# A change to a kernel

A Trainium2 kernel in raw Bass. Each change is traced through the code before it is run; then its result is given, and at the end why.

## The inputs

From the reference program:

~~~python
kernel_name = 'mk_adaln_attn_ffn_d1_seqx_r2_ef2d9a'
~~~

The reference program's inputs, by name, type and shape:

~~~text
x: float32 [2, 2048, 512]
itok_B_0_63: int32 [2]
itok_B_0_8: int32 [2]
L0_cond_W: float32 [64, 512, 512]
L0_cond_b: float32 [64, 512]
L0_attn_w_qkv: float32 [1536, 512]
L0_attn_w_out: float32 [512, 512]
L0_attn_alibi_slopes: float32 [16]
L0_cond2_W1: float32 [10, 512, 128]
L0_cond2_b1: float32 [10, 128]
L0_cond2_W2: float32 [10, 128, 512]
L0_cond2_b2: float32 [10, 512]
L0_cond2_gamma: float32 [10, 512]
L0_cond2_beta: float32 [10, 512]
L0_ffn_weight_int8: int8 [512, 512]
L0_ffn_weight_scale: float32 [512, 1]
L0_ffn_bias: float32 [512]
~~~

## The kernel

This version passes the check below. Parts that the changes do not touch are left out, as marked.

~~~python
from contextlib import ExitStack
import numpy as np
import concourse.bass as bass
from concourse import mybir
ALU = mybir.AluOpType
ACT = mybir.ActivationFunctionType
AX = mybir.AxisListType
F32 = mybir.dt.float32
F32R = mybir.dt.float32r
BF16 = mybir.dt.bfloat16
I32 = mybir.dt.int32
RMAX = bass.bass_isa.ReduceOp.max
P = 128
HG = 4
CH = 512
TT = CH // P
SLOTS = 2
BANKS = 2
EVAC = 2
NORMED = 3
ON_ACT = ("rt", "a", "zt")
STAGED = 3
YRING = 4
GRING = 8
NUM_LAG = 2
LAG = 6
REGROUP = 1
INVERT = 2
ROWS = 3
NORM = 6
MAGIC = 12582912.0
UNSEEN = -1e12
SOFT_EPS = 4e-6
LN_EPS = 1e-5
SCALE_EPS = 1e-5
QMAX = 127.0
class Piece:
    def __init__(self, head, kb, q0, width, bank, at):
        self.head, self.kb, self.q0, self.width, self.bank, self.at = head, kb, q0, width, bank, at
class Job:
    def __init__(self, name, parts, after=(), start=0, end=0, lag=EVAC):
        self.name, self.parts, self.after, self.start, self.end, self.lag = name, parts, after, start, end, lag
        self.at = None
        self.index = None
        self.needs = None
def number(jobs):
    i = 0
    for job in jobs:
        if job.parts:
            job.index = i
            i += 1
        job.needs = max([a.index + 1 for a in job.after if a.parts], default=None)
    return jobs
def cond_jobs(j, start=0, end=0):
    xt = Job(("xt", j), [0.45], (), start, end)
    return [xt, Job(("h", j), [0.86] * 4, (xt,), start, end)]
def after_jobs(j, start=0, end=0, late=0, evac=EVAC, normed=NORMED):
    o = Job(("o", j), [0.86] * 4, (), start, end)
    rt = Job(("rt", j), [0.45], (o,), start, late, evac)
    b2 = Job(("b2", j), [], (rt,), start, late, 0)
    a = Job(("a", j), [0.86], (rt,), start, late, evac)
    w2 = Job(("w2", j), [0.86], (a, b2), start, late, evac)
    norm = Job(("norm", j), [], (w2,), start, late, 0)
    zt = Job(("zt", j), [0.45], (norm,), start, late, normed)
    return [o, rt, b2, a, w2, norm, zt]
def woven(jobs_of, tiles, n=2):
    return number([job for j in tiles[::n] for step in zip(*[jobs_of(j + i) for i in range(n)]) for job in step])
def ranks(items):
    n, r = {"dve": 0, "act": 0, "norm": 0}, []
    for job in items:
        eng = "act" if job.name[0] in ON_ACT else "norm" if job.name[0] == "n" else "dve"
        n[eng] += 1
        r.append((eng, n[eng]))
    return r, n
class Group:
    def __init__(self, n_chunks, others, has_next, opens=False, slack=0.0, tight=False, apart=()):
        self.pairs, self.chunk, self.units, self.first, self.last = [], [], [], [], []
        self.first_unit, self.last_unit = [], []
        def unit(c, *pairs):
            self.units.append([len(self.pairs) + i for i in range(len(pairs))])
            self.pairs += pairs
            self.chunk += [c] * len(pairs)
        def both(c, *blocks):
            return [[Piece(2 * p + i, kb, q0, CH - q0, i, sum(CH - q for _, q in blocks[:n]))
                     for i in range(2) for n, (kb, q0) in enumerate(blocks)] for p in range(HG // 2)]
        for c in range(n_chunks):
            self.first.append(len(self.pairs))
# ... lines 88 to 92 left out
            unit(c, *both(c, (d + 1, P), (d + 3, 3 * P)))
            unit(c, [Piece(h, d + 2, 2 * P, CH - 2 * P, h // 2, h % 2 * 2 * P) for h in range(HG)])
            self.last.append(len(self.pairs) - 1)
            self.last_unit.append(len(self.units) - 1)
# ... lines 97 to 123 left out
        tracks += [[job for job in others if job.name[1] == j] for j in apart] + [projections, norms]
        self.events, current, part, left, order = [], None, 0, 0.0, []
        n_pairs, n_units = len(self.pairs), len(self.units)
        product_at = {}
# ... lines 128 to 131 left out
        for k in range(n_pairs):
            self.events.append(("qk", k))
            left = max(-1.0, min(left, 0.5)) + 0.9 + slack
            while True:
                if current is None:
# ... lines 137 to 140 left out
                    t = min(ready, key=lambda t: t[0].end)
                    if t[0].parts and left < 0.5 * t[0].parts[0] and t[0].end > k:
                        break
                    full = [job for job in order if job.parts][-BANKS:]
                    if not tight and t[0].parts and t[0].end > k and len(full) == BANKS and full[0].at + 2 > k:
                        break
                    current, part = t.pop(0), 0
                if current.parts:
                    if left < 0.5 * current.parts[part] and current.end > k:
                        break
                    self.events.append(("part", current, part))
                    left -= current.parts[part]
                    part += 1
                if part == len(current.parts):
                    self.events.append(("item" if current.parts else "step", current))
                    order.append(current)
                    current.at, current = k, None
            if k in product_at:
                self.events.append(("pv", product_at[k]))
        assert not any(tracks) and current is None
        number(order)
        self.items = [job for job in order if job.parts]
        self.operands = [job.name for job in self.items if job.name[0] in ("q", "k")]
        self.ranks, self.evacs = ranks(self.items)
    def item(self, *name):
        return [job.name for job in self.items].index(name)
def adaln_attn_ffn(nc, x, ids_cond, ids_lang, cond_w, cond_b, w_qkv, w_out, slopes, W1, b1, W2, b2,
                   gamma, beta, w8, w8_scale, bias, out):
    B, T, C = x.shape
    NH = slopes.shape[0]
    D = C // NH
    A = W1.shape[2]
    KC = C // P
    NG = NH // HG
    NC = T // CH
    KB = T // P
    assert D * HG == P and NG == KC and A == P and NC == 4 and B == 2
    SCALE = float(np.float32(1.0) / np.sqrt(np.float32(D)))
    plain = Group(NC, [], True)
    first = plain.first + [len(plain.pairs)]
    UNITS, PAIRS = len(plain.units), len(plain.pairs)
    opening = Group(NC, [job for j in range(TT, KB)
                         for job in cond_jobs(j, first[j // TT - 1], first[j // TT] - (12 if j >= 2 * TT else 5))], True, True, 1.5)
    def made_early(tiles, until):
        return [job for j in tiles for job in cond_jobs(j, 4, until)]
    spare_a = Group(NC, made_early(range(0, 6), PAIRS - 4), True, slack=0.5)
    spare_b = Group(NC, made_early(range(6, 12), PAIRS - 4), True, slack=0.5)
    closing = Group(NC, made_early(range(12, KB), first[3] - 1), True, slack=0.5)
    def done_late(tiles, start):
        return [job for j in tiles for job in after_jobs(j, start, PAIRS - 4, PAIRS - 2)]
    joining = Group(NC, done_late(range(0, 5), 8), True, slack=0.7)
    late_a = Group(NC, done_late(range(5, 11), 1), True, slack=0.7)
    late_b = Group(NC, done_late(range(11, KB), 1), True, slack=0.7)
    LATE = (joining, late_a, late_b)
    DONE = KB - TT
    APART = DONE - 2
    ending = Group(NC, [job for j in range(DONE) for job in
                        after_jobs(j, first[j // TT + 1] + LAG + NORM, first[NC] - 9 + j - KB + TT, first[NC] - 1, 1, 2)], False, slack=1.0, tight=True,
                   apart=range(APART, DONE))
    TOTAL = B * NG * PAIRS
    SETUP = 3 * KC + 2 * KC
    PRO = SETUP + 2 * TT + 3
    NPROJ = 3 * HG + 1
    def runs(b):
        return list(enumerate((opening, spare_a, spare_b, closing) if b == 0 else (joining, late_a, late_b, ending)))
    def batch_of(g, name):
        return (0 if g is opening else 1) if name[0] in ("xt", "h") else (1 if g is ending else 0)
    starts, n = {}, (PRO, PRO, 0)
    for b in range(B):
        for hg, g in runs(b):
            starts[b, hg] = n
            n = tuple(v + w for v, w in zip(n, (len(g.items), g.evacs["dve"], g.evacs["act"])))
    REST, REST_DVE, REST_ACT = n
    PRO_JOBS = woven(cond_jobs, range(TT))
    columns = [after_jobs(j) for j in range(DONE, KB)]
    END_JOBS = number([column[s - i] for s in range(len(columns[0]) + TT) for i, column in reversed(list(enumerate(columns)))
                       if 0 <= s - i < len(column)])
    END_ITEMS = [job for job in END_JOBS if job.parts]
    END_RANKS, END_EVACS = ranks(END_ITEMS)
    PLACES = 2 + KB - APART
    def place(b, j):
        return (2 + j - APART, 0) if b == B - 1 and j >= APART else (j % 2, (b * KB + j) // 2)
    def tiles_in(a):
        return 1 if a >= 2 else (B * KB - (KB - APART)) // 2
    def for_groups(body):
        for b in range(B):
            for hg, g in runs(b):
                body(b, hg, b * NG + hg, g, starts[b, hg])
    with ExitStack() as ctx:
        def sb(name, shape, dt=F32):
            return ctx.enter_context(nc.sbuf_tensor(name, shape, dt))
        def sem(name):
            return ctx.enter_context(nc.semaphore(name))
        hT = sb("hT", [P, KC, T])
        kst = sb("kst", [P, HG, T], F32R)
        qmv = sb("qmv", [P, 2, HG, CH], F32R)
        stage = sb("stage", [P, 2, CH], F32R)
        vv = sb("vv", [P, KB, P])
        wT = sb("wT", [P, 3, KC, P])
        oT = sb("oT", [P, NG, T])
        yb = sb("yb", [P, YRING, 2 * CH])
        gb = sb("gb", [P, GRING, 2 * CH])
        den = sb("den", [P, CH])
        rec = sb("rec", [P, HG * CH // P])
        rrow = sb("rrow", [HG, CH])
        area = sb("area", [P, 23 * 256])
        ident = sb("ident", [P, P])
        ones = sb("ones", [P, D])
        unseen = sb("unseen", [P, P])
        heads = unseen[0:HG, :]
        unseen16 = sb("unseen16", [P, P], BF16)
        ident16 = sb("ident16", [P, P], BF16)
        cbias = sb("cbias", [P, KC])
        b1c = sb("b1c", [P, 1])
        gam = sb("gam", [P, KC])
        bet = sb("bet", [P, KC])
        stats = sb("stats", [P, PLACES, 6])
        mv = sb("mv", [P, PLACES, 2])
        vare = sb("vare", [P, PLACES])
        half = sb("half", [P, PLACES])
        rstd = sb("rstd", [P, PLACES])
        shift = sb("shift", [P, PLACES])
        amax = sb("amax", [P, B * KB])
        am = sb("am", [P, 4])
        slp = sb("slp", [NH, 2])
        idt = sb("idt", [1, 4 * B], I32)
        sc = ctx.enter_context(nc.psum_tensor("sc", [P, SLOTS, 2, CH], F32))
        it = ctx.enter_context(nc.psum_tensor("it", [P, BANKS, CH], F32))
        ov = ctx.enter_context(nc.psum_tensor("ov", [P, CH], F32))
        dn = ctx.enter_context(nc.psum_tensor("dn", [P, CH], F32))
        qal = nc.dram_tensor("qal", [NH, 4, T], F32, kind="Internal").ap()
        kal = nc.dram_tensor("kal", [NH, 4, T], F32, kind="Internal").ap()
        wT_d = nc.dram_tensor("wT_d", [NG, P, 3, KC, P], F32, kind="Internal").ap()
        woT_d = nc.dram_tensor("woT_d", [P, KC, C], F32, kind="Internal").ap()
        w8T_d = nc.dram_tensor("w8T_d", [P, KC, C], BF16, kind="Internal").ap()
        rec_d = nc.dram_tensor("rec_d", [HG, CH], F32, kind="Internal").ap()
        z_d = nc.dram_tensor("z_d", [P, KC, T], F32, kind="Internal").ap()
        h_d = nc.dram_tensor("h_d", [P, KC, T], F32, kind="Internal").ap()
        o_d = nc.dram_tensor("o_d", [P, NG, T], F32, kind="Internal").ap()
        x1_d = nc.dram_tensor("x1_d", [KB, P, C], F32, kind="Internal").ap()
        s_ids = sem("s_ids")
        s_slp = sem("s_slp")
        s_raw = [sem(f"s_raw_{i}") for i in range(3)]
        s_w8f = sem("s_w8f")
        s_const = sem("s_const")
        s_chain = sem("s_chain")
        s_zero = sem("s_zero")
        s_al = sem("s_al")
        s_wst = sem("s_wst")
        s_wc = sem("s_wc")
        s_bw = sem("s_bw")
        s_x = [sem(f"s_x_{i}") for i in range(2)]
        s_res = [sem(f"s_res_{i}") for i in range(PLACES)]
        s_wt = sem("s_wt")
        s_hst = [sem(f"s_hst_{i}") for i in range(2)]
        s_hl = sem("s_hl")
        s_ost = sem("s_ost")
        s_otl = [sem(f"s_otl_{i}") for i in range(2)]
        s_item = sem("s_item")
        s_evac = sem("s_evac")
        s_evac_act = sem("s_evac_act")
        s_hi = sem("s_hi")
        s_op = sem("s_op")
        s_qk = sem("s_qk")
        s_s2 = sem("s_s2")
        s_y = sem("s_y")
        s_g = sem("s_g")
        s_y2 = sem("s_y2")
        s_g2 = sem("s_g2")
        s_num = sem("s_num")
        s_pv = sem("s_pv")
        s_out = sem("s_out")
        s_den = sem("s_den")
        s_rec = sem("s_rec")
        s_row = sem("s_row")
        s_norm = sem("s_norm")
        s_b2 = [sem(f"s_b2_{i}") for i in range(PLACES)]
        s_u = [sem(f"s_u_{i}") for i in range(PLACES)]
        s_rstd = [sem(f"s_rstd_{i}") for i in range(PLACES)]
        s_zst = [sem(f"s_zst_{i}") for i in range(PLACES)]
        s_xst = [sem(f"s_xst_{i}") for i in range(PLACES)]
        s_amax = sem("s_amax")
        s_amx = sem("s_amx")
        s_amr = sem("s_amr")
        s_e = sem("s_e")
        s_e0 = [sem(f"s_e0_{i}") for i in range(NC)]
        s_x1 = [sem(f"s_x1_{i}") for i in range(3)]
        s_br = sem("s_br")
        s_mx = sem("s_mx")
        s_last = sem("s_last")
        s_piece = sem("s_piece")
        s_q1 = sem("s_q1")
        s_q2 = sem("s_q2")
        s_bb = sem("s_bb")
        s_mm8 = sem("s_mm8")
        s_o1 = sem("s_o1")
        s_ad = sem("s_ad")
        s_ap = sem("s_ap")
        s_bd = sem("s_bd")
        s_st = sem("s_st")
        def views(*sizes):
            at, r = 0, []
            for n in sizes:
                r.append(area[:, at:at + n])
                at += n
            return r
        wc, xin, xT = views(KC * C, 2 * C, KC * 2 * P)
        woT, w1, w2, b2row, res, resT, hid = views(KC * C, KC * A, C, C, 2 * C, KC * 2 * P, 2 * P)
        wc, woT, w1 = (v.rearrange("p (k m) -> p k m", k=KC) for v in (wc, woT, w1))
        xin, res = (v.rearrange("p (t c) -> p t c", t=2) for v in (xin, res))
        xT, resT = (v.rearrange("p (t k n) -> p t k n", t=2, k=KC) for v in (xT, resT))
        hid = hid.rearrange("p (t n) -> p t n", t=2)
        hst = area[:, 8 * C:10 * C].rearrange("p (t k n) -> p t k n", t=2, k=KC)
        otl = oT[:, NG - 1, 0:2 * C].rearrange("p (t k n) -> p t k n", t=2, k=NG)
        ring_y = yb[:, :, :].rearrange("p a n -> p (a n)")
        ring_g = gb[:, :, :].rearrange("p a n -> p (a n)")
        late_h = [hT[:, k, DONE * P:KB * P] for k in range(KC)]
        res = [res[:, a] for a in range(2)] + late_h[0:2] + [ring_y[:, i * C:(i + 1) * C] for i in range(KB - DONE)]
        hid = [hid[:, a] for a in range(2)] + [stage[:, i, 0:P].bitcast(F32) for i in range(2)] + [area[:, 7 * C + i * P:7 * C + (i + 1) * P] for i in range(KB - DONE)]
        resT = [resT[:, a] for a in range(2)] + [h.rearrange("p (k n) -> p k n", k=KC) for h in late_h[2:4]] + [
                ring_y[:, (KB - DONE + i) * C:(KB - DONE + i + 1) * C].rearrange("p (k n) -> p k n", k=KC) for i in range(KB - DONE)]
        wqkv_raw = oT[:, 0:3, :].rearrange("p s (m c) -> p s m c", m=KC)
        woT_raw = oT[:, 3, :].rearrange("p (m c) -> p m c", m=KC)
        w8_f = hT[:, :, T - C:T]
        w8_raw = hT[:, :, CH:CH + 2 * C].bitcast(I32)
        woT_s = gb[:, 0:2, :].rearrange("p a n -> p (a n)").rearrange("p (m c) -> p m c", m=KC)
        wqT_s = gb[:, 2:8, :].rearrange("p a n -> p (a n)").rearrange("p (g s k n) -> p g s k n", g=NG, s=3, k=KC)
        w8T_s = area[:, 2 * KC * C:2 * KC * C + KC * C // 2].bitcast(BF16).rearrange("p (m c) -> p m c", m=KC)
        idx = yb[0:64, 0:2, :].rearrange("p a n -> p (a n)").bitcast(I32)
        z0 = kst[:, :, :].bitcast(F32)
        zq = yb[:, :, :].rearrange("p a n -> p (a n)").bitcast(BF16).rearrange("p (a k n) -> p a k n", a=4, k=KC)
        w8T = wT[:, :, :, :].rearrange("p s k n -> p (s k n)").bitcast(BF16)[:, 0:KC * C].rearrange("p (m c) -> p m c", m=KC)
        wsrow = vv[:, 0:4, :].rearrange("p t n -> p (t n)")
        spread = vv[:, 4, :]
        brow = wT[:, :, :, :].rearrange("p s k n -> p (s k n)")[:, KC * C // 2:KC * C // 2 + C]
        tmp = area[:, 0:4 * C].rearrange("p (a c) -> p a c", a=4)
        block = ctx.enter_context(nc.Block())
        x_t = x.rearrange("b (j p) d -> b j p d", p=P)
        out_t = out.rearrange("b (c t p) d -> b c p t d", p=P, t=TT)
        wq_t = w_qkv.rearrange("(s m p) c -> p s m c", s=3, p=P)
        def final(m):
            if m < KB:
                return oT[:, :, m * P:(m + 1) * P]
            return ring_g[:, (m - KB) * C:(m - KB + 1) * C].rearrange("p (k n) -> p k n", k=KC)
        SUMS = [0, 2 * ((TOTAL - sum(len(pairs) for pairs in plain.units[-3:])) % GRING), KB - TT, KB]
        ON_POOL = list(range(2 * TT)) + list(range(KB + 2 * TT, 2 * KB))
        ON_DVE = list(range(2 * TT, DONE)) + list(range(KB, KB + 2 * TT)) + list(range(DONE, KB))
        def loaded(m):
            return next(s_x1[i] for i in range(len(SUMS) - 1) if m - KB < SUMS[i + 1])
        def biased_by(m):
            return (s_bb, ON_POOL.index(m) + 1) if m in ON_POOL else (s_bd, ON_DVE.index(m) + 1)
        brow_k = brow.rearrange("p (k n) -> p k n", k=KC)
        def tmp_k(m):
            return tmp[:, m % 4, :].rearrange("p (k n) -> p k n", k=KC)
        def yview(n):
            return yb[:, n % YRING, :].rearrange("p (h n) -> p h n", h=2)
        def gview(n):
            return gb[:, n % GRING, :].rearrange("p (h n) -> p h n", h=2)
        def products_until(n):
            return n // PAIRS * UNITS + plain.unit_of[n % PAIRS] + 1
        def lagging(g, carry, lag):
            at = {}
            for c in range(NC):
                k = g.last[c] + LAG + lag
                if k < PAIRS or carry:
                    at.setdefault(k % PAIRS, []).append((c, k >= PAIRS))
            return at
        def end_bank(i):
            n = (i - REST) % (BANKS + 2 * SLOTS)
            return it[:, n] if n < BANKS else sc[:, (n - BANKS) // 2, (n - BANKS) % 2]
        def ops_before(g, G):
            return 2 if g is opening else 2 * NC * G + 4
        def zs_before(b, j):
            order = [job.name[1] for g in ((ending,) if b == B - 1 else LATE) for job in g.items if job.name[0] == "zt"]
            n = KB * b
            return n + (order.index(j - 2) + 1 if j >= 2 else 0)
        @block.sync
        def _(sp):
            def load_x(b, j):
                sp.dma_start(xin[:, j % 2], x_t[b, j]).then_inc(s_x[j % 2], 16)
            def load_res(b, j):
                a, _ = place(b, j)
                sp.dma_start(res[a], x_t[b, j]).then_inc(s_res[a], 16)
            def operand(which, c, hg):
                dst, al = (qmv[:, c % 2].bitcast(F32), qal) if which == 0 else (kst[:, :, c * CH:(c + 1) * CH].bitcast(F32), kal)
                for h in range(HG):
                    src = [stage[h * D:(h + 1) * D, part, :].bitcast(F32) for part in range(2)]
                    for group, part in ((1, 0), (2, which), (3, 1 - which)):
                        sp.dma_start(dst[group * D:(group + 1) * D, h, :], src[part]).then_inc(s_op, 16)
                sp.dma_start(dst[0:4], al[bass.ds(hg * HG, HG), :, c * CH:(c + 1) * CH]
                             .rearrange("h r n -> r h n")).then_inc(s_op, 16)
            def load_made(c):
                chunk = slice(c * CH, (c + 1) * CH)
                sp.dma_start(hT[:, :, chunk], h_d[:, :, chunk]).then_inc(s_hl, 16)
            def keep_outputs(c):
                sp.wait_ge(s_norm, (NG - 1) * NC + c + 1)
                chunk = slice(c * CH, (c + 1) * CH)
                sp.dma_start(o_d[:, :, chunk], oT[:, :, chunk]).then_inc(s_ost, 16)
            def load_outputs(j):
                sp.wait_ge(s_ost, 16 * max(3, j // TT + 1))
                sp.dma_start(otl[:, j % 2], o_d[:, :, j * P:(j + 1) * P]).then_inc(s_otl[j % 2], 16)
            def cond_weights(b, cid):
                sp.dma_start(wc, cond_w[bass.ds(cid, 1)].rearrange("a (k p) m -> p (a k) m", p=P)).then_inc(s_wc, 16)
                with nc.allow_non_contiguous_dma(reason="vectors of 512"):
                    sp.dma_start(cbias[:, :], cond_b[bass.ds(cid, 1)].rearrange("a (k p) -> p (a k)", p=P)).then_inc(s_wc, 16)
            def after_weights(lid):
                def bw(dst, src):
                    sp.dma_start(dst, src).then_inc(s_bw, 16)
                bw(woT, woT_d)
                bw(w1, W1[bass.ds(lid, 1)].rearrange("a (k p) m -> p (a k) m", p=P))
                bw(w2, W2[bass.ds(lid, 1)].rearrange("a p m -> p (a m)"))
                bw(b2row, b2[bass.ds(lid, 1)].to_broadcast([P, C]))
                with nc.allow_non_contiguous_dma(reason="vectors of 512"):
                    bw(b1c[:, :], b1[bass.ds(lid, 1)].rearrange("a p -> p a"))
                    bw(gam[:, :], gamma[bass.ds(lid, 1)].rearrange("a (k p) -> p (a k)", p=P))
                    bw(bet[:, :], beta[bass.ds(lid, 1)].rearrange("a (k p) -> p (a k)", p=P))
            sp.dma_start(idt[0:1, 0:2 * B], ids_cond.bitcast(I32).rearrange("(a n) -> a n", a=1)).then_inc(s_ids, 16)
            sp.dma_start(idt[0:1, 2 * B:4 * B], ids_lang.bitcast(I32).rearrange("(a n) -> a n", a=1)).then_inc(s_ids, 16)
            sp.dma_start(slp[:, 0:1], slopes.rearrange("(h a) -> h a", a=1)).then_inc(s_slp, 16)
            for j in range(2):
                load_x(0, j)
            sp.wait_ge(s_ids, 32)
            cids = [sp.value_load(idt[0:1, 2 * b:2 * b + 1], min_val=0, max_val=cond_w.shape[0] - 1) for b in range(B)]
            lids = [sp.value_load(idt[0:1, 2 * (B + b):2 * (B + b) + 1], min_val=0, max_val=W1.shape[0] - 1) for b in range(B)]
            cond_weights(0, cids[0])
            sp.dma_start(wqkv_raw, wq_t).then_inc(s_raw[0], 16)
            sp.dma_start(w8_raw, w8.bitcast(I32).rearrange("(m p) c -> p m c", p=P)).then_inc(s_raw[2], 16)
            sp.dma_start(woT_raw, w_out.rearrange("(m p) c -> p m c", p=P)).then_inc(s_raw[1], 16)
            sp.wait_ge(s_chain, 5)
            sp.dma_start(qal, kst[0:NH, :, :].bitcast(F32)).then_inc(s_al, 16)
            sp.wait_ge(s_chain, 9)
            sp.dma_start(kal, kst[32:32 + NH, :, :].bitcast(F32)).then_inc(s_al, 16)
            for i, job in enumerate(PRO_JOBS):
                if job.name[0] == "xt":
                    sp.wait_ge(s_item, i + 1)
                    load_x(0, job.name[1] + 2)
            sp.wait_ge(s_evac, 2 * TT + 3 * KC)
            sp.dma_start(wT_d.rearrange("g p s k n -> p g s k n"), wqT_s).then_inc(s_wst, 16)
            sp.dma_start(wT[:, :, :, :], wqT_s[:, 0]).then_inc(s_wt, 16)
            sp.wait_ge(s_al, 32)
            sp.wait_ge(s_zero, 2)
            sp.wait_ge(s_evac, 2 * TT + 3 * KC + 1)
            operand(0, 0, 0)
            sp.wait_ge(s_evac, PRO)
            operand(1, 0, 0)
            sp.dma_start(woT_d, woT_s).then_inc(s_wst, 16)
            sp.dma_start(w8T_d, w8T_s).then_inc(s_wst, 16)
            def regroup(G, c):
                n = G * NC + c
                sp.wait_ge(s_out, n + 1)
                if n:
                    sp.wait_ge(s_row, 16 * n)
                sp.dma_start(rec[:, :], den[0:P:D, :].rearrange("h (a n) -> h a n", n=HG * CH // P)).then_inc(s_den, 16)
            def rows(G, c):
                n = G * NC + c
                sp.wait_ge(s_rec, n + 1)
                if n:
                    sp.wait_ge(s_norm, n)
                sp.dma_start(rrow[:, :].rearrange("h (a n) -> h a n", n=HG * CH // P), rec[:, :]).then_inc(s_row, 16)
            def after(b, job, i, done):
                what, j = job.name
# ... lines 502 to 512 left out
                elif what == "zt":
# ... lines 514 to 517 left out
                    sp.dma_start((hT if b == B - 1 else z_d)[:, :, tok], resT[a]).then_inc(s_zst[a], 16)
            def group(b, hg, G, g, bases):
                base, dve_base, act_base = bases
                carry = g is not opening
# ... lines 522 to 544 left out
                for e in g.events:
# ... lines 546 to 587 left out
                    item += 1
            for_groups(group)
            def load_sums(i):
                tiles = slice(SUMS[i], SUMS[i + 1])
                sp.dma_start(ring_g[:, tiles.start * C:tiles.stop * C].rearrange("p (j c) -> p j c", c=C),
                             x1_d[tiles].rearrange("j p c -> p j c")).then_inc(s_x1[i], 16)
# ... lines 594 to 620 left out
        def _(pool):
# ... lines 622 to 646 left out
            def after(b, job, base):
# ... lines 648 to 654 left out
                elif what == "norm":
# ... lines 656 to 661 left out
                    pool.tensor_scalar(res[a], res[a], rstd[:, a:a + 1], shift[:, a:a + 1],
                                       ALU.mult, ALU.add).then_inc(s_u[a], 1)
            def group(b, hg, G, g, bases):
                base = bases[0]
                def scored(k):
                    n = G * PAIRS + k
                    y = yview(n)
                    pool.wait_ge(s_g, n + 1)
                    pool.tensor_tensor(y, y, y, ALU.mult).then_inc(s_y2, 1)
# ... lines 671 to 679 left out
                if k is not None:
                    scored(k)
            for_groups(group)
            def biased(m):
                if m >= KB:
                    pool.wait_ge(loaded(m), 16)
                pool.tensor_tensor(final(m), final(m), brow_k, ALU.add).then_inc(s_bb, 1)
# ... lines 687 to 705 left out
        def _(act):
            def one_plus_g_squared(n):
                act.wait_ge(s_g, n + 1)
                act.activation(gview(n), gview(n), ACT.Square, bias=1.0).then_inc(s_g2, 1)
            def after(b, job, item, z_before):
# ... lines 711 to 723 left out
                elif what == "zt":
# ... lines 725 to 727 left out
                    r.then_inc(s_evac_act, 1)
            def group(b, hg, G, g, bases):
                after_pair = {}
                k = 0
# ... lines 732 to 750 left out
            act.wait_ge(s_wst, 48)
            for_groups(group)
            for n in range(TOTAL - NUM_LAG, TOTAL):
                one_plus_g_squared(n)
# ... lines 755 to 776 left out
        def _(pe):
            pe.wait_ge(s_const, 2)
            def emptied(i, of, dve_base, act_base, norm_base=0, before=None):
                if i < 0 and before is None:
                    pe.wait_ge(s_evac, dve_base + i + 1)
                elif i < 0:
                    emptied(len(before.items) + i, before.ranks, dve_base - before.evacs["dve"], act_base - before.evacs["act"],
                            norm_base - before.evacs["norm"])
                elif of[i][0] == "dve":
                    pe.wait_ge(s_evac, dve_base + of[i][1])
                elif of[i][0] == "norm":
                    pe.wait_ge(s_norm, norm_base + of[i][1])
                else:
                    pe.wait_ge(s_evac_act, act_base + of[i][1])
            def straight(i):
                if i >= BANKS:
                    pe.wait_ge(s_evac, i - BANKS + 1)
                return it[:, i % BANKS]
            def transposes(dst, srcs):
                for i, s in enumerate(srcs):
                    r = pe.transpose(dst[:, i * P:(i + 1) * P], s, ident[:, :])
                return r
            def compute(bank, job, part, b, G, of, dve_base, act_base, norm_base=0, wT=wT):
                what, c = job.name[0:2]
                ends = dict(start=(part == 0), stop=(part == KC - 1))
                if part == 0:
                    if job.needs:
                        emptied(job.needs - 1, of, dve_base, act_base, norm_base)
                    elif what == "q" and len(job.name) == 2:
                        pe.wait_ge(s_evac, dve_base)
                if what in ("q", "k", "v"):
                    if part == 0 and job.name == ("q", 0, "next"):
                        pe.wait_ge(s_wt, 16 * (G + 1))
                    if what in ("q", "k"):
                        r = pe.matmul(bank, wT[:, "qk".index(what), part, :], hT[:, part, c * CH:(c + 1) * CH], **ends)
                    else:
                        tok = slice(c * CH + part * P, c * CH + (part + 1) * P)
                        for k in range(KC):
                            r = pe.matmul(bank[:, part * P:(part + 1) * P], hT[:, k, tok], wT[:, 2, k, :],
                                          start=(k == 0), stop=(k == KC - 1))
                    return r
# ... lines 818 to 826 left out
                elif what == "h":
                    if part == 0 and j == 0:
                        pe.wait_ge(s_wc, 32 * (b + 1))
                    for k in range(KC):
                        r = pe.matmul(bank[:, part * P:(part + 1) * P], wc[:, k, part * P:(part + 1) * P],
                                      xT[:, a, k, :], start=(k == 0), stop=(k == KC - 1))
                elif what == "o":
                    if part == 0:
                        if b == B - 1 and j >= DONE:
                            pe.wait_ge(s_piece, j - DONE + 1)
# ... lines 837 to 840 left out
                        if j == 0:
                            pe.wait_ge(s_bw, 16 * 7 * (b + 1))
                    o = oT[:, part, tok] if b == B - 1 else otl[:, j % 2, part, :]
                    r = pe.matmul(bank, o, woT[:, part, :], **ends)
                elif what in ("rt", "zt"):
                    if what == "zt":
# ... lines 847 to 854 left out
            def whole(bank, job, b, of, dve_base, act_base):
                for part in range(len(job.parts)):
                    r = compute(bank, job, part, b, 0, of, dve_base, act_base)
                r.then_inc(s_item, 1)
            for i, job in enumerate(PRO_JOBS):
# ... lines 860 to 866 left out
            def project_first(what, i):
                bank = straight(i)
                pe.wait_ge(s_evac, i - (what == "v"))
                for part in range(KC):
                    r = compute(bank, Job((what, 0), []), part, 0, 0, None, 2 * TT, 0, wT=wqT_s[:, 0])
                r.then_inc(s_item, 1)
            project_first("q", i)
# ... lines 874 to 884 left out
            def products(G, g, u):
                i = u % UNITS
                n0 = G * PAIRS + (g.units[i][0] if u >= 0 else plain.units[i][0] - PAIRS)
                pieces = [(n0 + m, piece) for m, k in enumerate(plain.units[i]) for piece in plain.pairs[k]]
                pieces.sort(key=lambda p: (p[1].kb, p[1].head))
                pe.wait_ge(s_num, n0 + len(plain.units[i]))
                for dst, is_v in ((ov, True), (dn, False)):
                    for n, p in pieces:
                        lhsT = vv[:, p.kb, p.head * D:(p.head + 1) * D] if is_v else ones[:, :]
                        r = pe.matmul(dst[p.head * D:(p.head + 1) * D, p.q0:p.q0 + p.width], lhsT,
                                      gview(n)[:, p.bank, p.at:p.at + p.width], start=(p.kb == 0), stop=(i in g.last_unit))
                r.then_inc(s_pv, 1)
            def group(b, hg, G, g, bases):
                base, dve_base, act_base = bases
                item, carry = 0, g is not opening
                norm_base = max(0, G * NC - 1)
                for e in g.events:
                    if e[0] == "qk":
# ... lines 903 to 907 left out
                        for what, at in (("q", g.first[c]), ("k", g.first[c] + 2 * TT * c)):
                            if k == at:
                                own = g.operands.index((what, c)) + 1 if (what, c) in g.operands else -2 * (c == 0 and carry)
                                pe.wait_ge(s_op, 16 * NPROJ * (ops_before(g, G) + own))
                        for p in g.pairs[k]:
                            out = slot[:, p.bank, p.at:p.at + p.width]
# ... lines 914 to 918 left out
                        r.then_inc(s_qk, 1)
                    elif e[0] == "part":
                        d = batch_of(g, e[1].name)
                        if e[2] == 0:
# ... lines 923 to 930 left out
                                    g.ranks, dve_base, act_base, norm_base)
                    elif e[0] == "item":
                        r.then_inc(s_item, 1)
                        item += 1
                    elif e[0] == "pv":
                        u = e[1]
                        if u < 0 and g is opening:
                            continue
                        c = next(c for c in range(NC) if u % UNITS <= g.last_unit[c])
                        if u % UNITS == g.first_unit[c] and (c or carry):
                            pe.wait_ge(s_out, G * NC + c)
                        if u >= 0 and u == g.first_unit[c] + TT * c:
                            own = c >= 2 or c and not carry
                            pe.wait_ge(s_evac, dve_base + (g.ranks[g.item("v", c)][1] if own else 0))
                        products(G, g, u)
                before[0] = g
            pe.wait_ge(s_const, 12)
            before = [None]
            for_groups(group)
            for u in plain.late:
                products(B * NG, plain, u)
            pe.wait_ge(s_g, TOTAL)
            pe.wait_ge(s_evac, REST_DVE)
            pe.wait_ge(s_evac_act, REST_ACT)
            for i, job in enumerate(END_ITEMS):
                if i >= BANKS + 2 * SLOTS:
                    emptied(i - BANKS - 2 * SLOTS, END_RANKS, REST_DVE, REST_ACT)
                whole(end_bank(REST + i), job, B - 1, END_RANKS, REST_DVE, REST_ACT)
            pe.wait_ge(s_amx, 2)
            pe.transpose(dn[:, 0:P], spread, ident[:, :]).then_inc(s_mx, 1)
            pe.wait_ge(s_evac, REST_DVE + END_EVACS["dve"])
            pe.wait_ge(s_evac_act, REST_ACT + END_EVACS["act"])
            pe.wait_ge(s_e, 32)
            for n in range(B * NC):
                pe.wait_ge(s_q2, n + 1)
                for t in range(TT):
                    m = n * TT + t
                    if m >= 4:
                        pe.wait_ge(s_o1, m - 3)
                    for k in range(KC):
                        r = pe.matmul(sc[:, m // 2 % 2, m % 2], zq[:, n % 4, k, t * P:(t + 1) * P], w8T[:, k, :],
                                      start=(k == 0), stop=(k == KC - 1))
                    r.then_inc(s_mm8, 1)
        @block.vector
        def _(dve):
            def empty(name, b, i, done, his, v_free, q_free, k_free, parity=0):
                what, c = name[0:2]
                src = it[:, parity] if not isinstance(i, int) else it[:, i % BANKS] if i < REST else end_bank(i)
                a, m = (c % 2, (b * KB + c) // 2) if what in ("xt", "h") else place(b, c)
                tok = slice(c * P, (c + 1) * P)
                feat = src.rearrange("p (k n) -> p k n", k=KC)
                dve.wait_ge(s_item, i + 1)
                if what == "v":
                    if v_free is not None:
                        dve.wait_ge(s_pv, v_free)
                    dve.tensor_copy(vv[:, c * TT:(c + 1) * TT, :].rearrange("p t n -> p (t n)"), src).then_inc(s_evac, 1)
                elif what in ("q", "k"):
                    scale = SCALE if what == "q" else 1.0
                    free = q_free if what == "q" else k_free
                    if free is not None:
                        dve.wait_ge(s_qk, free)
                    if not (isinstance(his, int) and his == 0):
                        dve.wait_ge(s_op, 16 * NPROJ * his)
                    dve.tensor_scalar(stage[:, 0, :], src, scale, None, ALU.mult).then_inc(s_hi, 1)
                    dve.wait_ge(s_hi, his + 1)
                    dve.scalar_tensor_tensor(out=stage[:, 1, :], in0=src, scalar=scale, in1=stage[:, 0, :].bitcast(F32),
                                             op0=ALU.mult, op1=ALU.subtract).then_inc(s_evac, 1)
                elif what == "xt":
                    dve.tensor_copy(xT[:, a], feat).then_inc(s_evac, 1)
                elif what == "h":
                    dve.wait_ge(s_wc, 32 * (b + 1))
                    if b:
                        dve.wait_ge(s_hst[a], 16 * (c // 2))
                    dve.tensor_tensor(hst[:, a] if b else hT[:, :, tok], feat,
                                      cbias[:, :].unsqueeze(2).to_broadcast([P, KC, P]), ALU.add).then_inc(s_evac, 1)
                elif what == "o":
                    dve.wait_ge(s_res[a], 16 * (m + 1))
                    dve.tensor_tensor(res[a], src, res[a], ALU.add).then_inc(s_evac, 1)
                elif what == "w2":
                    dve.wait_ge(s_b2[a], m + 1)
                    dve.tensor_tensor(res[a], src, res[a], ALU.add).then_inc(s_evac, 1)
                    dve.wait_ge(s_evac, done)
                    dve.bn_stats(stats[:, a, :], res[a]).then_inc(s_u[a], 1)
                    dve.wait_ge(s_u[a], 4 * m + 1)
                    dve.bn_aggr(mv[:, a, :], stats[:, a, :]).then_inc(s_u[a], 1)
                    dve.wait_ge(s_u[a], 4 * m + 2)
                    dve.tensor_scalar(vare[:, a:a + 1], mv[:, a, 1:2], LN_EPS, None, ALU.add).then_inc(s_u[a], 1)
            def largest(b, j, done):
                a, _ = place(b, j)
                dve.wait_ge(s_evac_act, done)
                dve.tensor_reduce(amax[:, b * KB + j:b * KB + j + 1], resT[a].rearrange("p k n -> p (k n)"), AX.X,
                                  ALU.max, apply_absolute_value=True).then_inc(s_amax, 1)
            n_link = [0]
            def link(ins):
                n_link[0] += 1
                ins.then_inc(s_chain, 1)
                dve.wait_ge(s_chain, n_link[0])
            dve.wait_ge(s_const, 3)
            dve.wait_ge(s_slp, 16)
            link(dve.tensor_scalar(kst[0:NH, 0, :], idx[0:NH, :], -1.0, None, ALU.mult))
            link(dve.tensor_scalar(kst[0:NH, 1, :], idx[0:NH, :], 0.0, slp[:, 0:1], ALU.mult, ALU.add))
            link(dve.tensor_copy(kst[0:NH, 2, :], kst[0:NH, 0, :].bitcast(F32)))
            link(dve.tensor_tensor(slp[:, 1:2], slp[:, 0:1], kst[0:NH, 1, 0:1].bitcast(F32), ALU.subtract))
            link(dve.tensor_scalar(kst[0:NH, 3, :], idx[0:NH, :], 0.0, slp[:, 1:2], ALU.mult, ALU.add))
            link(dve.tensor_scalar(kst[32:32 + NH, 1, :], idx[32:32 + NH, :], 1.0, None, ALU.mult))
            link(dve.tensor_scalar(kst[32:32 + NH, 3, :], idx[32:32 + NH, :], 1.0, None, ALU.mult))
            link(dve.tensor_copy(kst[32:32 + NH, 0, :], kst[0:NH, 1, :].bitcast(F32)))
            link(dve.tensor_copy(kst[32:32 + NH, 2, :], kst[0:NH, 3, :].bitcast(F32)))
            for i, job in enumerate(PRO_JOBS):
                empty(job.name, 0, i, i + 1, 0, None, None, None)
            i = 2 * TT
            for s in range(3):
                for m in range(KC):
                    dve.wait_ge(s_item, i + 1)
                    dve.tensor_copy(wqT_s[:, m, s].rearrange("p k n -> p (k n)"), it[:, i % BANKS]).then_inc(s_evac, 1)
                    i += 1
            empty(("q", 0), 0, i, i + 1, 0, None, None, None)
            empty(("v", 0), 0, i + 1, i + 2, 1, None, None, None)
            i += 2
            dve.wait_ge(s_raw[2], 16)
            dve.tensor_copy(w8_f, w8_raw[:, :, 0:2 * C:2]).then_inc(s_w8f, 1)
            for m in range(2 * KC):
                dve.wait_ge(s_item, i + 1)
                dst = woT_s[:, m, :] if m < KC else w8T_s[:, m - KC, :]
                dve.tensor_copy(dst, it[:, i % BANKS]).then_inc(s_evac, 1)
                i += 1
            empty(("k", 0), 0, i, i + 1, 1, None, None, None)
            dve.wait_ge(s_wst, 48)
            def numerator(n):
                dve.wait_ge(s_y2, n + 1)
                dve.wait_ge(s_g2, n + 1)
                dve.tensor_tensor(gview(n), gview(n), yview(n), ALU.add).then_inc(s_num, 1)
            def out_slice(hg, c):
                if isinstance(hg, int):
                    return oT[:, hg, c * CH:(c + 1) * CH]
                return oT[:, :, c * CH:(c + 1) * CH][:, bass.ds(hg, 1), :].rearrange("p a n -> p (a n)")
            def output(G, hg, g, u, c, first_one):
                dve.wait_ge(s_pv, G * UNITS + u + 1)
                n = G * NC + c
                if not first_one:
                    dve.wait_ge(s_den, 16 * n)
                if G == NG:
                    dve.wait_ge(s_ost, 16 * (c + 1))
                dve.tensor_copy(out_slice(hg, c), ov[:, :])
                dve.tensor_scalar(den[:, :], dn[:, :], SOFT_EPS, None, ALU.add).then_inc(s_out, 1)
            def invert(G, c):
                dve.wait_ge(s_den, 16 * (G * NC + c + 1))
                dve.reciprocal(rec[:, :], rec[:, :]).then_inc(s_rec, 1)
            def divide(i, bank, G, hg, c):
                dve.wait_ge(s_item, i + 1)
                o = out_slice(hg, c)
                dve.tensor_tensor(o, o, bank, ALU.mult).then_inc(s_norm, 1)
            def group(b, hg, G, g, bases):
                base, dve_base, act_base = bases
                carry = g is not opening
                prev_hg = (hg - 1) if not isinstance(hg, int) or hg else NG - 1
                inverts = lagging(g, carry, INVERT)
                item, his = 0, 0
                reduced = []
                def empty_item(name, item, his):
                    what, c = name[0:2]
                    d = batch_of(g, name)
                    v_free = q_free = k_free = None
                    last = g.first[NC - 1]
                    def units_over(c):
                        return g.first_unit[NC - 1] + TT * (c + 1) if c < NC - 1 else UNITS
                    def pairs_over(c):
                        return last + 2 * TT * (c + 1) if c < NC - 1 else PAIRS
# ... lines 1099 to 1102 left out
                    elif what in ("q", "k", "v"):
# ... lines 1104 to 1108 left out
                        elif carry:
                            q_free = G * PAIRS
                    empty(name, d, base + item, dve_base + g.ranks[item][1], ops_before(g, G) + his, v_free, q_free, k_free, (base + item) % BANKS)
                def scored(k):
                    n = G * PAIRS + k
                    if n >= GRING:
                        dve.wait_ge(s_pv, products_until(n - GRING))
                    dve.wait_ge(s_y, n + 1)
                    dve.tensor_tensor(gview(n), sc[:, n % SLOTS], yview(n), ALU.mult).then_inc(s_g, 1)
                    if n >= NUM_LAG:
                        numerator(n - NUM_LAG)
                    while reduced and reduced[0][0] < k:
                        largest(*reduced.pop(0)[1:])
                    for c, prev in inverts.get(k, []):
                        invert(G - 1 if prev else G, c)
                k = None
                for e in g.events:
# ... lines 1126 to 1130 left out
                    elif e[0] == "item":
# ... lines 1132 to 1135 left out
                        elif eng == "dve":
                            empty_item(e[1].name, item, his)
                        elif e[1].name[0] == "zt":
                            reduced.append((k, batch_of(g, e[1].name), e[1].name[1], act_base + rank))
                        his += e[1].name[0] in ("q", "k")
                        item += 1
                    elif e[0] == "pv":
# ... lines 1143 to 1155 left out
            def output_prev(G, hg, u, c):
                dve.wait_ge(s_pv, G * UNITS + u + 1)
                dve.wait_ge(s_den, 16 * ((G - 1) * NC + c))
                if G == NG + 1:
                    dve.wait_ge(s_ost, 16 * NC)
                dve.tensor_copy(out_slice(hg, c), ov[:, :])
                dve.tensor_scalar(den[:, :], dn[:, :], SOFT_EPS, None, ALU.add).then_inc(s_out, 1)
            for_groups(group)
            for n in range(TOTAL - NUM_LAG, TOTAL):
                numerator(n)
# ... lines 1166 to 1176 left out
            def biased(m):
                if m >= KB:
                    dve.wait_ge(loaded(m), 16)
                elif m >= DONE:
                    dve.wait_ge(s_xst[place(B - 1, m)[0]], 16)
                dve.tensor_tensor(final(m), final(m), brow_k, ALU.add).then_inc(s_bd, 1)
# ... lines 1183 to 1217 left out
_INS = ['x', 'itok_B_0_63', 'itok_B_0_8', 'L0_cond_W', 'L0_cond_b', 'L0_attn_w_qkv', 'L0_attn_w_out',
        'L0_attn_alibi_slopes', 'L0_cond2_W1', 'L0_cond2_b1', 'L0_cond2_W2', 'L0_cond2_b2', 'L0_cond2_gamma',
        'L0_cond2_beta', 'L0_ffn_weight_int8', 'L0_ffn_weight_scale', 'L0_ffn_bias']
def kernel(**inputs):
# ... lines 1222 to 1225 left out
    for name in _INS:
        a = np.ascontiguousarray(inputs[name])
        if a.dtype.kind in "iu":
            a = a.astype(np.int64)
        arrays[f"in_{name}_dram"] = a
        args.append(nc.dram_tensor(f"in_{name}_dram", a.shape, mybir.dt.from_np(a.dtype), kind="ExternalInput").ap())
    args.append(nc.dram_tensor("out_0_dram", inputs["x"].shape, F32, kind="ExternalOutput").ap())
# ... lines 1233 to 1236 left out
~~~

## The check

Each version is built for the chip and then run in the instruction-level simulator with its race detector on. The run must end, and the outputs must be finite and agree with the reference within bounds. A version can fail by a data race, a semaphore race, a deadlock, NaN or inf, wrong values, a read of memory that it has not written, or a refusal by the build. The simulator fills memory that was never written with NaN and refuses most reads of bytes that still belong to an earlier tile.

## Change 1, to the kernel above

~~~diff
--- before.py
+++ after.py
@@ -200,7 +200,7 @@
     TOTAL = B * NG * PAIRS
     SETUP = 3 * KC + 2 * KC
     PRO = SETUP + 2 * TT + 3
-    NPROJ = 3 * HG + 1
+    NPROJ = 4
     def runs(b):
         return list(enumerate((opening, spare_a, spare_b, closing) if b == 0 else (joining, late_a, late_b, ending)))
     def batch_of(g, name):
@@ -275,6 +275,7 @@
         w8T_d = nc.dram_tensor("w8T_d", [P, KC, C], BF16, kind="Internal").ap()
         rec_d = nc.dram_tensor("rec_d", [HG, CH], F32, kind="Internal").ap()
         z_d = nc.dram_tensor("z_d", [P, KC, T], F32, kind="Internal").ap()
+        st_d = nc.dram_tensor("st_d", [2, P, 2, CH], F32, kind="Internal").ap()
         h_d = nc.dram_tensor("h_d", [P, KC, T], F32, kind="Internal").ap()
         o_d = nc.dram_tensor("o_d", [P, NG, T], F32, kind="Internal").ap()
         x1_d = nc.dram_tensor("x1_d", [KB, P, C], F32, kind="Internal").ap()
@@ -301,6 +302,7 @@
         s_evac_act = sem("s_evac_act")
         s_hi = sem("s_hi")
         s_op = sem("s_op")
+        s_sd = sem("s_sd")
         s_qk = sem("s_qk")
         s_s2 = sem("s_s2")
         s_y = sem("s_y")
@@ -421,12 +423,17 @@
             def load_res(b, j):
                 a, _ = place(b, j)
                 sp.dma_start(res[a], x_t[b, j]).then_inc(s_res[a], 16)
+            n_operand = [0]
             def operand(which, c, hg):
                 dst, al = (qmv[:, c % 2].bitcast(F32), qal) if which == 0 else (kst[:, :, c * CH:(c + 1) * CH].bitcast(F32), kal)
-                for h in range(HG):
-                    src = [stage[h * D:(h + 1) * D, part, :].bitcast(F32) for part in range(2)]
-                    for group, part in ((1, 0), (2, which), (3, 1 - which)):
-                        sp.dma_start(dst[group * D:(group + 1) * D, h, :], src[part]).then_inc(s_op, 16)
+                n = n_operand[0]
+                n_operand[0] += 1
+                if n >= 2:
+                    sp.wait_ge(s_op, 16 * NPROJ * (n - 1))
+                sp.dma_start(st_d[n % 2], stage[:, :, :].bitcast(F32)).then_inc(s_sd, 16)
+                sp.wait_ge(s_sd, 16 * (n + 1))
+                for group, part in ((1, 0), (2, which), (3, 1 - which)):
+                    sp.dma_start(dst[group * D:(group + 1) * D], st_d[n % 2, :, part].rearrange("(h p) n -> p h n", h=HG)).then_inc(s_op, 16)
                 sp.dma_start(dst[0:4], al[bass.ds(hg * HG, HG), :, c * CH:(c + 1) * CH]
                              .rearrange("h r n -> r h n")).then_inc(s_op, 16)
             def load_made(c):
@@ -990,7 +997,7 @@
                     if free is not None:
                         dve.wait_ge(s_qk, free)
                     if not (isinstance(his, int) and his == 0):
-                        dve.wait_ge(s_op, 16 * NPROJ * his)
+                        dve.wait_ge(s_sd, 16 * his)
                     dve.tensor_scalar(stage[:, 0, :], src, scale, None, ALU.mult).then_inc(s_hi, 1)
                     dve.wait_ge(s_hi, his + 1)
                     dve.scalar_tensor_tensor(out=stage[:, 1, :], in0=src, scalar=scale, in1=stage[:, 0, :].bitcast(F32),
~~~

### Trace

1. Hunks, in order.
- `NPROJ` goes from 13 to 4. It is the multiplier in every wait on `s_op`.
- A new DRAM tensor `st_d` [2, 128, 2, 512] fp32 is added.
- A new semaphore `s_sd` is added.
- `operand` on SP gains a counter `n`, a wait on `s_op` for n ≥ 2, a DMA `stage` → `st_d[n % 2]` on `s_sd`, and a wait on `s_sd`. Three DMAs from `st_d` into `qmv`/`kst` replace twelve SBUF-to-SBUF DMAs. The `al` DMA is unchanged.
- In VectorE `empty` for q/k, the wait before `stage` is overwritten moves from `s_op` to `s_sd`.

The SP, PE and DVE `group` bodies are partly left out, so the call sites of `operand` inside groups and the waits in front of them are not visible.

2. Do the new DMAs move the same bytes? `D * HG == P` gives D = 32. The old code wrote `dst[group*32+p, h, n] = stage[h*32+p, part, n]`. In the new code `st_d[slot, :, part]` is [128, 512], and `(h p) n -> p h n` with h = 4 gives [32, 4, 512] with element (p, h, n) = row h*32+p. The destination `dst[group*D:(group+1)*D]` is [32, 4, 512], so the mapping matches. The regrouping sits on the DRAM side. The Trainium skill, DMA: Bandwidth & Descriptors, names that side as the place for such blocking, since an SBUF pattern takes partitions from dim 0 only. Both sides are F32 through `bitcast`, so there is no cast on the SP queue, and runs are 2 KiB contiguous.

3. Who writes `st_d` before it is read? The same call does: `dma_start(st_d[n % 2], stage...)` covers both parts in full, and `sp.wait_ge(s_sd, 16 * (n + 1))` precedes the three reads. `stage` has both parts written by VectorE before `s_evac`. The prologue calls wait on `s_evac ≥ 21` (q copy, item 20) and `s_evac ≥ PRO` = 20 + 8 + 3 = 31 (k copy). The read-after-write on `st_d` is closed.

4. Can different increments meet a wait on `s_sd`? SP waits for each staging DMA before going on, so only one is ever in flight. The values 16, 32, … each mean that exactly that many copies have landed. VectorE's `s_sd ≥ 16*his` means staging copies 0..his−1 are done, and those are now the only DMA readers of `stage` for q/k. Does `his` count as `n` does? Each operand formerly added 16*13 to `s_op`, and `his` multiplied that figure, so `his` counts operand calls. In the prologue q is n = 0 and k has `his` = 1, so it waits for 16.

5. Reuse of a `st_d` slot. Call n overwrites slot n % 2, last read by call n−2. The guard is `s_op ≥ 64*(n-1)`.
- n = 2 waits for 64. Issued on `s_op` so far are four DMAs of call 0 and four of call 1, 128 in all.
- n = 3 waits for 128 with 192 issued.
- The last call has the same one-call gap.

The count names call n−2 only if call n−1 cannot contribute before call n−2 has finished.

6. Is call n−1 ordered after the completion of call n−2? In the old code it was, through a chain: VectorE waited `s_op ≥ 16*NPROJ*his` before writing `stage` for operand `his`, and SP issued that operand's DMAs only after the resulting `s_evac`. At most one batch was in flight on `s_op`, so every multiple of 208 was exact. The last hunk removes that wait. VectorE now waits only for the staging copy of the previous operand, which completes before that operand's four `s_op` DMAs are even issued. SP's own wait reaches back two calls, not one. The increments of two batches can therefore be unordered on `s_op`.

7. The prologue with numbers. `operand(0,0,0)` issues four DMAs. SP waits on `s_evac ≥ 31`, and then `operand(1,0,0)` has n = 1 and no `s_op` wait. Does `s_evac ≥ 31` imply that call 0 landed? The printed VectorE path to it waits on `s_item`, `s_raw[2]`, `s_sd ≥ 16` and `s_hi`, and none on `s_op`. PE's `project_first` waits on `s_evac`. No printed line orders the batches. So `s_op` = 64 can be formed from, say, three DMAs of call 0 and one of call 1, or from partial increments of several. The Trainium skill, DMA: Bandwidth & Descriptors, states that HWDGE completion is not FIFO per issuing engine and that a count shared by DMAs in flight can pass before the earlier one has landed. The `al` DMA has 4 partitions, so k = 4 and 12 of its 16 arrive at issue, without any data.

8. Which waits use the ambiguous value?
- SP at n = 2 waits `s_op ≥ 64` before overwriting `st_d[0]`. Call 1 is issued earlier in SP's own program order, so both batches are candidates.
- PE waits `s_op ≥ 64*(ops_before + own)`. For `opening`, c = 0: `ops_before` = 2. If q0 is not among the group's operands, `own` = −2*(c == 0 and carry) = 0, so the wait is 128, which is the full total of calls 0 and 1. That value is exact only while call 2 is unissued, or if call 2's increments are ordered after that total or after this wait. Call 2's guard asks for 64 alone, so its increments may fill 128 while call 1 is incomplete, unless an unseen wait holds it. PE's wait could then be met by increments of two different calls.

The first of these rests on printed lines alone, apart from whatever precedes call 2 in the SP `group`. That call could inherit order if its `s_evac` wait follows a PE wait for 128. For c = 1 in `opening`, the branches that could set `q_free` are partly in lines left out. Even so, q and k projections within a group follow each other with only `s_sd` between them, so the missing order recurs over many later calls.

9. Deadlock? Every `s_op` wait scales with `NPROJ` = 4 = three DMAs plus one, so the totals are reachable. SP's new waits name only its own earlier DMAs. VectorE's wait is met earlier than before, so no cycle is added.

10. Other users of `stage`: `hid[2:4]` alias `stage[:, i, 0:P]` for the APART tiles in `ending`. Their former competitors were the `s_op` DMAs. The reader is now the staging copy, which finishes before those DMAs are issued, so any ordering through `s_op` or `s_qk` still covers it. SBUF and PSUM do not grow, and one semaphore more is used.

11. Weighing. Layout, counts and first writes are right, and there is no hang. The fault is the loss of the wait that kept every batch on `s_op` apart from the next. Waits at multiples of 64 on SP and PE can now be met by increments of two different calls. Any write-after-read on `st_d` or early read of `qmv`/`kst` would be a consequence of that wait and come after it. The forecast is a semaphore race on `s_op`, with a data race on `st_d` as the second candidate.

Verdict before the run: it fails with a semaphore race (chance of passing: 14 in 100).

### Result

The version failed with a semaphore race.

~~~text
SemaphoreRace: SP (I-160) increments semaphore 134:s_op from 192 to 208 and is not ordered after PE (I-7431)'s wait for it >= 192, which can be met by SP (I-155) (incremented it to 192) and also by this update: on hardware the wait may pass after either.
~~~

## Trying a fix

Step 6 found this fault. Call 2 ends at 192 with I-155, which PE (I-7431) awaits; I-160 is call 3's first `s_op` increment, to 208. The repair here is to wait for batch n−1 before batch n is issued; in `operand`, one wait serves every call.

~~~diff
--- before.py
+++ after.py
@@ -429,8 +429,8 @@
                 n = n_operand[0]
                 n_operand[0] += 1
-                if n >= 2:
-                    sp.wait_ge(s_op, 16 * NPROJ * (n - 1))
                 sp.dma_start(st_d[n % 2], stage[:, :, :].bitcast(F32)).then_inc(s_sd, 16)
                 sp.wait_ge(s_sd, 16 * (n + 1))
+                if n:
+                    sp.wait_ge(s_op, 16 * NPROJ * n)
                 for group, part in ((1, 0), (2, which), (3, 1 - which)):
                     sp.dma_start(dst[group * D:(group + 1) * D], st_d[n % 2, :, part].rearrange("(h p) n -> p h n", h=HG)).then_inc(s_op, 16)
~~~

Call n adds to `s_op` only after 64*n, the exact total of all earlier calls, so each PE multiple of 64 counts whole batches. Call n−1's wait for 64*(n−1) also frees `st_d[n % 2]`, so the old guard can go. SP waits only for DMAs it has already issued, so no deadlock is added. The remaining risk is an ordering in left-out lines that rested on VectorE's old `s_op` wait; it looks small. Chance of passing: 88 in 100.

The patched version passed the check.

The run confirms that batch-by-batch issue removes the `s_op` race and that the doubt about left-out lines in the forecast did not come true; the patched version was not run on a chip. The patch cures the fault. The staging copy into the other slot may still overlap the previous call's reads from `st_d`.

## Why change 1 failed

The rule comes from the Trainium skill, DMA: Bandwidth & Descriptors: with DMAs in flight on one semaphore, a later one's completions can fill an earlier one's count. Among DMA increments, one that a wait did not count is safe only when it is ordered after the wait, or after the increments that the wait counted.

In the earlier kernel `dve.wait_ge(s_op, 16 * NPROJ * his)` supplied the second order: it held back the next `stage` write, and so the next call.

The trace in hindsight. Step 6 decided it. Step 5 already held the deciding numbers: 128 awaited with 192 issued before call 3.

Steps 7 and 8 placed the ambiguity at 64 and 128, but the message names 192. That would fit step 8's caveat that call 2 may inherit order from PE's wait for 128. Its closing remark, on projections separated only by `s_sd`, is likely the case that was met. Steps 6 and 8 rested in part on left-out lines of SP's `group`, and step 8 left open whether q0 is among the group's operands. The patched version also orders the reuse of a `st_d` slot, the trace's second candidate: call n−1 has waited for all of call n−2 before call n is reached.

To carry over. When a wait on a shared DMA semaphore is moved to an earlier semaphore, check whether it was also what kept batches from overlapping. A count names batch n only if the increments of batch n+1 are ordered after the full total through n, or after the wait for it.
